# A change to a kernel

A Trainium2 kernel in raw Bass. Each change is traced through the code before it is run; then its result is given, and at the end why.

## The inputs

From the reference program:

~~~python
kernel_name = 'mk_perceiver_d1_seqx_r2_40a6de'
~~~

The reference program's inputs, by name, type and shape:

~~~text
x: float32 [4, 128, 512]
ctx_1024: float32 [4, 2048, 512]
L0_xattn_Wq: float32 [512, 512]
L0_xattn_bq: float32 [512]
L0_xattn_Wk: float32 [512, 512]
L0_xattn_bk: float32 [512]
L0_xattn_Wv: float32 [512, 512]
L0_xattn_bv: float32 [512]
L0_xattn_Wo: float32 [512, 512]
L0_xattn_bo: float32 [512]
L0_attn_Wq: float32 [512, 512]
L0_attn_Wk: float32 [512, 512]
L0_attn_Wv: float32 [512, 512]
L0_attn_Eq: float32 [129, 32]
L0_attn_Ek: float32 [129, 32]
L0_attn_Ev: float32 [129, 32]
L0_ffn_Wq: float32 [512, 512]
L0_ffn_bq: float32 [512]
L0_ffn_Wk: float32 [512, 512]
L0_ffn_bk: float32 [512]
L0_ffn_Wv: float32 [512, 512]
L0_ffn_bv: float32 [512]
L0_ffn_Wp: float32 [512, 512]
L0_ffn_bp: float32 [512]
L0_ffn_Wr: float32 [15, 512]
L0_ffn_br: float32 [15]
L0_ffn_Ws: float32 [2, 512]
L0_ffn_bs: float32 [2]
L0_ffn_temperature: float32 [16, 1, 1]
L0_ffn_query_embedding: float32 [16, 1, 32]
~~~

## The kernel

This version passes the check below. Parts that the changes do not touch are left out, as marked.

~~~python
from contextlib import ExitStack
import concourse.bass as bass
import numpy as np
from concourse import mybir
F32 = mybir.dt.float32
F32R = mybir.dt.float32r
BF16 = mybir.dt.bfloat16
ACT = mybir.ActivationFunctionType
ALU = mybir.AluOpType
AX = mybir.AxisListType
P = 128
B = 4
D = 512
C = D // P
H = 16
HD = D // H
J = P // HD
G = B * C
SK = 2048
T = SK // P
# ... lines 21 to 23 left out
SCALE = float(HD) ** -0.5
def program(nc, a, out):
    with ExitStack() as ctx:
        def sb(name, shape, dt=F32):
            return ctx.enter_context(nc.sbuf_tensor(name, shape, dt))
# ... lines 29 to 31 left out
        blocks = sb("blocks", [P, G, J, P])
        s_buf = sb("s_buf", [P, 2, B * H, P])
        raw = sb("raw", [P, C, D])
        x_hi = sb("x_hi", [P, C, D], F32R)
        x_lo = sb("x_lo", [P, C, D], F32R)
        w_hi = sb("w_hi", [P, 2, C, D], F32R)
        w_lo = sb("w_lo", [P, 2, C, D], F32R)
# ... lines 39 to 51 stand in the diff
        ek_parts = sb("ek_parts", [3 * HD, 3, 2 * P], BF16)
# ... lines 53 to 58 stand in the diff
        temp = sb("temp", [P, H])
        soft = sb("soft", [P, 3, H])
        rmax = sb("rmax", [P, B * H])
        rsum = sb("rsum", [P, B * H])
        rinv = sb("rinv", [P, B * H])
        w_gate = sb("w_gate", [P, C, NG])
# ... lines 65 to 68 left out
        ps = ctx.enter_context(nc.psum_tensor("ps", [P, 8, 512], F32))
# ... lines 70 to 73 left out
        y_ln0, y_ln = v_buf[:, 1], v_buf[:, 0]
# ... lines 75 to 80 left out
        k_parts = as_bf16(s_buf[:, 0, 32:56, :], 3 * 2048).rearrange("p (r c n) -> p r c n", r=3, c=C)
        q_pack = as_bf16(s_buf[:, 0, 0:32, :], 8192)
        k_pack = extra[:, :].bitcast(BF16)
        probs_t = s_buf[:, 1].rearrange("p (g j) q -> p g j q", j=J)
# ... lines 85 to 103 stand in the diff
        def schedule(eng, first, stage, last):
            first()
            stage(0, 0)
            with eng.Fori(0, (T - 4) // 2) as i:
# ... lines 108 to 170 left out
        def _(pe):
            mm = nc.tensor.matmul
            PARTS = ((0, 0), (0, 1), (1, 0))
            x_parts, w_parts = (x_hi, x_lo), (w_hi, w_lo)
            def transposes(y, banks, k):
                for c in range(C):
                    for b in range(B):
                        if c == 0:
                            pe.wait_ge(s["ln_done"], B * k + b + 1)
                        last = nc.tensor.transpose(ps[:, banks + c, b * P:(b + 1) * P], y[:, b, c * P:(c + 1) * P], ident[:])
                    last.then_inc(s["tr_done"], 1)
            def proj_t(slot, bank, done, hg):
                for n, (u, v) in enumerate(PARTS):
                    for c in range(C):
                        last = mm(ps[:, bank, :], w_parts[v][:, slot, c, hg * P:(hg + 1) * P], x_parts[u][:, c, :],
                                  start=n + c == 0, stop=n == 2 and c == C - 1)
                last.then_inc(done, 1)
            def proj_n(slot, bank, done, b):
                for n, (u, v) in enumerate(PARTS):
                    for c in range(C):
                        last = mm(ps[:, bank, :], x_parts[u][:, c, b * P:(b + 1) * P], w_parts[v][:, slot, c, :],
                                  start=n + c == 0, stop=n == 2 and c == C - 1)
                last.then_inc(done, 1)
# ... lines 194 to 200 left out
                pe.wait_ge(s["wsplit_lo"], n + 1)
            def project(t):
                pe.wait_ge(s["ctx_lo"], C * t + C)
# ... lines 204 to 209 stand in the diff
                        proj_n(1, n % 2, s["kv_psum"], n - 4)
            def score(t):
                for g in range(G):
                    b, hg = divmod(g, C)
# ... lines 214 to 219 left out
            def attend(t, p, first=False, final=False):
                for b in range(B):
# ... lines 222 to 226 left out
                    for hg in range(C):
                        for j in range(J):
                            h = hg * J + j
                            last = mm(ps[j * HD:(j + 1) * HD, 4 + b, hg * P:(hg + 1) * P],
                                      v_buf[:, p, b, h * HD:(h + 1) * HD], s_buf[:, p, b * H + h, :],
# ... lines 232 to 238 stand in the diff
                pe.wait_ge(s["wq_in"], 16)
                pe.wait_ge(s["x_hi_done"], C)
                for hg in range(C):
                    for c in range(C):
# ... lines 243 to 249 stand in the diff
                score(t + 1)
                attend(t, p, first=isinstance(t, int) and t == 0)
            def last():
                attend(T - 1, 1, final=True)
# ... lines 254 to 271 left out
            def relative(parts, pack, psum_done, drained):
                for n in range(16):
                    drained(n)
                    for i in range(8):
                        r = 8 * n + i
                        rows = pack[0:3 * HD, :].rearrange("p (n q) -> p n q", q=P)[:, :, r]
# ... lines 278 to 281 left out
            def rk_free(n):
# ... lines 283 to 286 left out
                else:
                    pe.wait_ge(s["rk_evac"], n - 7)
            def rq_free(n):
                if n < 8:
                    pe.wait_ge(s["rk_evac"], 8 + n + 1)
                else:
                    pe.wait_ge(s["rq_evac"], n - 7)
            pe.wait_ge(s["tab_l"], 2)
            pe.wait_ge(s["qpack_in"], 16 * 12)
            relative(ek_parts, q_pack, s["rk_psum"], rk_free)
# ... lines 297 to 332 stand in the diff
            pe.wait_ge(s["ev_in"], 16)
# ... lines 334 to 400 stand in the diff
                last.then_inc(s["g_psum"], 1)
            weight_ready(7)
            for b in range(B):
                pe.wait_ge(s["ot3_lo"], b + 1)
                out_proj(1, b, s["y_psum"], b)
        @block.scalar
        def _(act):
            copy = nc.scalar.copy
# ... lines 409 to 411 left out
            def weight_hi(n):
                act.wait_ge(s["wraw_in"], 16 * (n + 1))
                act.wait_ge(s[WEIGHTS[n][1]], WEIGHTS[n][2])
                copy(w_hi[:, n % 2], raw[:]).then_inc(s["wsplit_hi"], 1)
# ... lines 416 to 421 left out
            def kv_copy(t, p, n):
                act.wait_ge(s["kv_psum"], 8 * t + n + 1)
                if n < 4:
                    if not (isinstance(t, int) and t == 0):
                        act.wait_ge(s["s_psum"], 16 * t)
                    nc.scalar.activation(k_t[:, n, :], ps[:, n % 2, :], ACT.Identity,
                                         bias=cols[:, 1, n:n + 1]).then_inc(s["kv_evac"], 1)
# ... lines 429 to 440 left out
            def exp(t, p, b):
                act.wait_ge(s["sub_done"], 4 * t + b + 1)
                part = s_buf[:, p, b * H:(b + 1) * H, :]
                nc.scalar.activation(part, part, ACT.Exp).then_inc(s["exp_done"], 1)
            def first():
# ... lines 446 to 450 left out
                copy(w_hi[:, 1], wv_raw).then_inc(s["wkv_hi"], 1)
                ln_std(0)
                act.wait_ge(s["cols_in"], 16)
                act.wait_ge(s["tab_l"], 2)
                for n in range(8):
                    kv_copy(0, 0, n)
# ... lines 457 to 462 stand in the diff
                    kv_copy(t + 1, 1 - p, n)
                    if n in (1, 2, 3, 4):
                        exp(t, p, n - 1)
                if isinstance(t, int) and t == 0:
# ... lines 467 to 473 left out
            def split_hi(c, bank):
                copy(x_hi[:, c, :], ps[:, bank, :]).then_inc(s["x_hi_done"], 1)
# ... lines 476 to 503 left out
            for hg in range(C):
                act.wait_ge(s["kr"], hg + 1)
                copy(k_parts[:, 1, hg, :], kf[:, hg, :]).then_inc(s["km"], 1)
            weight_hi(4)
            for b in range(B):
                act.wait_ge(s["v2_psum"], b + 1)
                copy(v_buf[:, 1, b, :], ps[:, b, :]).then_inc(s["v2_evac"], 1)
            weight_hi(5)
            for n in range(16):
# ... lines 513 to 552 stand in the diff
        def _(pool):
            pool.memset(ident[:], 0.0).then_inc(s["ident_done"], 1)
            pool.wait_ge(s["ident_done"], 1)
            pool.affine_select(out=ident[:], in_=ident[:], compare_op=ALU.not_equal, fill=1.0, base=0,
                               pattern=[[-1, P]], channel_multiplier=1).then_inc(s["ident_done"], 1)
# ... lines 558 to 572 left out
            pool.tensor_tensor(x_res[:], x_res[:], bo, ALU.add).then_inc(s["xb_done"], 1)
            pool.wait_ge(s["bv_in"], 16)
            def v_bias(t, p):
                for b in range(B):
                    pool.wait_ge(s["kv_evac"], 8 * t + 4 + b + 1)
                    pool.tensor_tensor(v_buf[:, p, b, :], v_buf[:, p, b, :], bv_all, ALU.add).then_inc(s["v_ready"], 1)
            def ctx_split(t):
                for c in range(C):
                    pool.wait_ge(s["ctx_hi"], C * t + c + 1)
                    pool.tensor_tensor(x_lo[:, c, :], raw[:, c, :], x_hi[:, c, :], ALU.subtract).then_inc(s["ctx_lo"], 1)
# ... lines 583 to 600 stand in the diff
                r = r_all[:, :].rearrange("p (o q) -> p o q", o=1).broadcast_to([P, H, P])
                pool.tensor_tensor(part, part, r, ALU.mult).then_inc(s["attn_pool"], 1)
            def first():
# ... lines 604 to 637 stand in the diff
            def layer_norm(k, ready):
                for b in range(B):
                    ready(b)
                    nc.vector.bn_stats(stats[:, b, :], x_res[:, b, :]).then_inc(s["stats_done"], 1)
                for b in range(B):
                    dve.wait_ge(s["stats_done"], B * k + b + 1)
                    nc.vector.bn_aggr(mean_var[:, b, :], stats[:, b, :]).then_inc(s["mv_done"], 1)
                dve.wait_ge(s["mv_done"], B * (k + 1))
                nc.vector.tensor_scalar(rstd[:], mean_var[:, :, 1], EPS, None, ALU.add).then_inc(s["var_done"], 1)
                dve.wait_ge(s["std_done"], k + 1)
                nc.vector.reciprocal(rstd[:], rstd[:]).then_inc(s["rstd_done"], 1)
                dve.wait_ge(s["rstd_done"], k + 1)
                for b in range(B):
                    y = y_ln0 if k == 0 else y_ln
                    nc.vector.tensor_scalar(y[:, b, :], x_res[:, b, :], mean_var[:, b, 0:1], rstd[:, b:b + 1],
                                            ALU.subtract, ALU.mult).then_inc(s["ln_done"], 1)
            dve.wait_ge(s["wkv_hi"], 1)
            tt(w_lo[:, 0], wk_raw, w_hi[:, 0], ALU.subtract).then_inc(s["wkv_lo"], 1)
            for c in range(C):
                dve.wait_ge(s["ctx_hi"], c + 1)
                tt(x_lo[:, c, :], raw[:, c, :], x_hi[:, c, :], ALU.subtract).then_inc(s["ctx_lo"], 1)
            dve.wait_ge(s["wkv_hi"], 2)
            tt(w_lo[:, 1], wv_raw, w_hi[:, 1], ALU.subtract).then_inc(s["wkv_lo"], 1)
            dve.wait_ge(s["x_in"], 16)
# ... lines 662 to 670 stand in the diff
                                            cols[rows, 0, hg:hg + 1], SCALE, ALU.add, ALU.mult).then_inc(s["q_evac"], 1)
            dve.wait_ge(s["rel_in"], 32)
            tt(eq_rel, eq_rel, ek_rel, ALU.mult).then_inc(s["pos_mul"], 1)
            dve.wait_ge(s["pos_mul"], 1)
            nc.vector.tensor_reduce(pos[:], eq_rel, AX.X, ALU.add).then_inc(s["pos_done"], 1)
            dve.wait_ge(s["small_in"], 48)
            nc.vector.scalar_tensor_tensor(soft[:, 0], temp[:], -1.0, temp[:], ALU.mult, ALU.min).then_inc(s["soft_a"], 1)
            def over_heads(t):
                return t[:, :].rearrange("p (o q) -> p o q", o=1).broadcast_to([P, H, P])
            def maxima(t, p):
                for b in range(B):
                    dve.wait_ge(s["s_evac"], 16 * t + 4 * b + 4)
                    nc.vector.tensor_reduce(m_part[:, b, :], s_buf[:, p, b * H:(b + 1) * H, :].rearrange("p h q -> p q h"),
                                            AX.X, ALU.max).then_inc(s["max_done"], 1)
                dve.wait_ge(s["max_done"], 4 * t + 4)
                nc.vector.tensor_reduce(m_all[:], m_part[:, :, :].rearrange("p b q -> p q b"), AX.X,
                                        ALU.max).then_inc(s["m_ready"], 1)
            def softmax(t, p):
                dve.wait_ge(s["m_ready"], t + 1)
# ... lines 690 to 708 stand in the diff
                    tt(part, part, over_heads(r_all), ALU.mult).then_inc(s["attn_dve"], 1)
            def first():
                maxima(0, 0)
# ... lines 712 to 714 left out
            def last():
                softmax(T - 1, 1)
            schedule(dve, first, stage, last)
            def split_lo(c, bank, n):
                dve.wait_ge(s["x_hi_done"], C * n + c + 1)
                tt(x_lo[:, c, :], ps[:, bank, :], x_hi[:, c, :], ALU.subtract).then_inc(s["x_lo_done"], 1)
# ... lines 721 to 730 stand in the diff
                split_lo(c, 4 + c, 2)
            for hg in range(C):
                dve.wait_ge(s["qh"], hg + 1)
                tt(q_rest[:, hg, :], k_t[:, hg, :], q_parts[:, 0, hg, :], ALU.subtract).then_inc(s["qr"], 1)
            for hg in range(C):
                dve.wait_ge(s["qm"], hg + 1)
                tt(q_parts[:, 2, hg, :], q_rest[:, hg, :], q_parts[:, 1, hg, :], ALU.subtract).then_inc(s["ql"], 1)
            kf = v_buf[:, 0]
            for hg in range(C):
                dve.wait_ge(s["kf_evac"], hg + 1)
                for j in range(J):
                    rows = slice(j * HD, (j + 1) * HD)
# ... lines 743 to 752 left out
            for n in range(16):
                dve.wait_ge(s["rq_psum"], n + 1)
                pm = pos[:, 8 * n:8 * n + 8].rearrange("p (m o) -> p m o", o=1).broadcast_to([P, 8, B * H])
                tt(s_buf[:, 0, :, 8 * n:8 * n + 8].rearrange("p n m -> p m n"),
                   ps[:, n % 8, :].rearrange("p (m n) -> p m n", m=8), pm, ALU.add).then_inc(s["rq_evac"], 1)
            dve.wait_ge(s["rq_evac"], 16)
            def keys(t, b):
                return t[:, b * H:(b + 1) * H].rearrange("p (h o) -> p h o", o=1).broadcast_to([P, H, P])
            lg4 = s_buf[:, 0].rearrange("p (j c b) q -> p j c b q", j=J, c=C)
            for b in range(B):
                for hg in range(C):
                    g = b * C + hg
                    dve.wait_ge(s["lg_psum"], g + 1)
                    part = lg4[:, :, hg, b, :]
                    tt(part, ps[:, g % 8, :].rearrange("p (j m) -> p j m", j=J), part, ALU.add).then_inc(s["lg_done"], 1)
# ... lines 768 to 787 stand in the diff
                    dst = out_t[j * HD:(j + 1) * HD, :, :, i]
                    tt(dst, ev_part[i * HD:(i + 1) * HD, :, :, j], dst, ALU.add).then_inc(s["ot2_done"], 1)
            dve.wait_ge(s["rinv2"], 1)
            for b in range(B):
# ... lines 792 to 836 stand in the diff
                part = ps[:, bank:bank + 4, :].rearrange("p a n -> p (a n)").rearrange("p (h m) -> p h m", m=P)
# ... lines 838 to 857 stand in the diff
            for b in range(B):
                dve.wait_ge(s["g_psum"], b + 1)
                tt(gate[:, b, :], ps[:, 4 + b, 0:NG], b_gate[:], ALU.add).then_inc(s["g_bias"], 1)
            dve.wait_ge(s["g_bias"], B)
            routed, shared = gate[:, :, 0:NR], gate[:, :, NR:NG]
            nc.vector.tensor_reduce(gtmp[:, :, 0], routed, AX.X, ALU.max).then_inc(s["g_max"], 1)
            nc.vector.tensor_reduce(gtmp[:, :, 1], shared, AX.X, ALU.max).then_inc(s["g_max"], 1)
            dve.wait_ge(s["g_max"], 2)
            tt(routed, routed, gtmp[:, :, 0:1].broadcast_to([P, B, NR]), ALU.subtract).then_inc(s["g_sub"], 1)
# ... lines 867 to 929 left out
~~~

## The check

Each version is built for the chip and then run in the instruction-level simulator with its race detector on. The run must end, and the outputs must be finite and agree with the reference within bounds. A version can fail by a data race, a semaphore race, a deadlock, NaN or inf, wrong values, a read of memory that it has not written, or a refusal by the build. The simulator fills memory that was never written with NaN and refuses most reads of bytes that still belong to an earlier tile.

## Change 1, to the kernel above

~~~diff
--- before.py
+++ after.py
@@ -39,13 +39,14 @@
         k_t = sb("k_t", [P, C, D])
         v_buf = sb("v_buf", [P, 2, B, D])
         extra = sb("extra", [P, 4096])
-        pool_tmp = extra[:, 0:2048]
+        pool_tmp = extra[:, 0:1024]
         bv_all = extra[:, 2048:2560]
         bo_all = extra[:, 2560:3072]
         m_part = extra[:, 3072:3584].rearrange("p (b q) -> p b q", b=B)
-        z_part = extra[:, 3584:3968].rearrange("p (n q) -> p n q", n=3)
+        z_part = extra[:, 1024:1536].rearrange("p (n q) -> p n q", n=4)
         ev_rel = extra[:, :].rearrange("p (l d) -> p l d", d=HD)
         bias3 = extra[:, 0:2048].rearrange("p (n e) -> p n e", n=4)
+        z_all = extra[:, 1536:1664]
         ident = sb("ident", [P, P])
         m_all = sb("m_all", [P, P])
         r_all = sb("r_all", [P, P])
@@ -53,6 +54,7 @@
         eq_parts = sb("eq_parts", [3 * HD, 3, 2 * P], BF16)
         pos = sb("pos", [P, P])
         cols = sb("cols", [P, 3, C])
+        bq_scaled = sb("bq_scaled", [P, C])
         stats = sb("stats", [P, B, 6])
         mean_var = sb("mean_var", [P, B, 2])
         rstd = sb("rstd", [P, B])
@@ -85,19 +87,19 @@
         lg = s_buf[:, 0].rearrange("p (n b) q -> p n b q", b=B)
         names = """x_in wq_in wk_in wv_in cols_in bv_in bo_in tab_in ctx_in ctx_hi ctx_lo wkv_hi wkv_lo wraw_in wsplit_hi wsplit_lo
             tab_h tab_r tab_m tab_l x_hi_done x_lo_done rel_in small_in
-            ident_done qzero stats_done mv_done var_done std_done rstd_done ln_done tr_done tr_evac q_psum q_evac xb_done
+            ident_done qzero stats_done mv_done var_done std_done rstd_done ln_done tr_done tr_evac q_psum q_evac q_evac_act bq_done xb_done
             pos_mul pos_done
             kv_psum kv_evac v_ready s_psum s_evac max_done m_ready sub_done exp_done
             sum_dve zadd zmore zpool z_done r_ready attn_dve attn_pool av_done
             ot_evac wo_psum x1_done
             ev_in qpack_in kpack_in qh qr qm ql kf_evac kh kr km kl
             q2_psum q2_evac q2_blocks k2_psum k2_blocks v2_psum v2_evac
-            rk_psum rk_evac rq_psum rq_evac lg_psum lg_done max2 sub2_dve sub2_pool exp2 sum2 rinv2
-            at_psum at_act at_dve av2 ev2 ot2_evac ot2_done back_psum back_mul x2_done
+            rk_psum rk_evac rq_psum rq_evac lg_psum lg_done max2 sub2 exp2 sum2 rinv2
+            at_psum at_done av2 ev2 ot2_evac ot2_done back_psum back_mul x2_done
             soft_a soft_b soft_c soft_d soft_e
             b3_in xp_done
-            q3_psum q3_bias q3_sq q3_ss q3_rt q3_rn q3_a q3_b q3_done q3t_psum q3t_evac k3_psum k3_blocks v3_psum v3_done
-            lg3_psum max3 sub3 exp3 sum3 rinv3 nrm3_dve nrm3_pool at3_psum at3_act at3_dve av3 ot3_evac ot3_hi ot3_lo
+            q3_psum q3_bias q3_sq q3_ss q3_rt q3_rn q3_rsp qe_done q3_a q3_done q3t_psum q3t_evac k3_psum k3_blocks k3_blocks_act v3_psum v3_done
+            lg3_psum max3 sub3 exp3 sum3 rinv3 rb_psum ot3_done at3_psum at3_done av3 ot3_evac ot3_hi ot3_lo
             g_psum g_bias g_max g_sub g_exp g_top g_c1 g_c2 g_c3 g_c4 g_c5 g_c6 y_psum fin_done out_done""".split()
         s = {n: sem(n) for n in names}
         block = ctx.enter_context(nc.Block())
@@ -204,6 +206,8 @@
                 for n in range(8):
                     if n >= 2 or not (isinstance(t, int) and t == 0):
                         pe.wait_ge(s["kv_evac"], 8 * t + n - 1)
+                    if isinstance(t, int) and t == 0 and n % 4 == 0:
+                        pe.wait_ge(s["wkv_lo"], 1 + n // 4)
                     if n < 4:
                         proj_t(0, n % 2, s["kv_psum"], n)
                     else:
@@ -232,7 +236,6 @@
                                       start=first and hg == 0, stop=final and hg == C - 1, skip_group_check=True)
                     last.then_inc(s["av_done"], 1)
             def first():
-                pe.wait_ge(s["wkv_lo"], 2)
                 project(0)
                 pe.wait_ge(s["ident_done"], 2)
                 transposes(y_ln0, 4, 0)
@@ -243,7 +246,8 @@
                         last = mm(ps[:, 4 + hg, :], wq_raw[:, c, hg * P:(hg + 1) * P], x_t0[:, c, :],
                                   start=c == 0, stop=c == C - 1)
                     last.then_inc(s["q_psum"], 1)
-                pe.wait_ge(s["q_evac"], 16)
+                pe.wait_ge(s["q_evac"], 8)
+                pe.wait_ge(s["q_evac_act"], 8)
                 score(0)
             def stage(t, p):
                 project(t + 1)
@@ -297,36 +301,40 @@
             pe.wait_ge(s["kpack_in"], 16 * 12)
             relative(eq_parts, k_pack, s["rq_psum"], rq_free)
             pe.wait_ge(s["k2_blocks"], 16)
+            def logits(b):
+                for hg in range(C):
+                    g = b * C + hg
+                    if g < 4:
+                        pe.wait_ge(s["rq_evac"], 8 + g + 1)
+                    else:
+                        pe.wait_ge(s["lg_done"], g - 3)
+                    for j in range(J):
+                        mm(ps[:, hg, j * P:(j + 1) * P], s_buf[:, 1, (j * C + hg) * B + b, :], ident[:],
+                           start=j == 0, stop=False, is_transpose=True, skip_group_check=True)
+                    mm(ps[:, hg, :], k_t[:, hg, b * P:(b + 1) * P], blocks[:, g].rearrange("p j m -> p (j m)"),
+                       start=False, stop=True, skip_group_check=True).then_inc(s["lg_psum"], 1)
+            def attention_t(b):
+                pe.wait_ge(s["exp2"], b + 1)
+                for hg in range(C):
+                    g = b * C + hg
+                    if g < 4:
+                        pe.wait_ge(s["rq_evac"], 12 + g + 1)
+                    else:
+                        pe.wait_ge(s["at_done"], g - 3)
+                    for j in range(J):
+                        last = nc.tensor.transpose(ps[:, 4 + hg, j * P:(j + 1) * P], lg[:, j * C + hg, b, :], ident[:])
+                    last.then_inc(s["at_psum"], 1)
+            for b in range(B):
+                logits(b)
+            for b in range(B):
+                attention_t(b)
+            pe.wait_ge(s["lg_done"], G)
             for g in range(G):
                 b, hg = divmod(g, C)
-                if g < 8:
-                    pe.wait_ge(s["rq_evac"], 8 + g + 1)
-                else:
-                    pe.wait_ge(s["lg_done"], g - 7)
-                for j in range(J):
-                    mm(ps[:, g % 8, j * P:(j + 1) * P], s_buf[:, 1, (j * C + hg) * B + b, :], ident[:],
-                       start=j == 0, stop=False, is_transpose=True, skip_group_check=True)
-                mm(ps[:, g % 8, :], k_t[:, hg, b * P:(b + 1) * P], blocks[:, g].rearrange("p j m -> p (j m)"),
-                   start=False, stop=True, skip_group_check=True).then_inc(s["lg_psum"], 1)
-            for g in range(G):
-                if g < 4:
-                    pe.wait_ge(s["lg_done"], G)
-                else:
-                    pe.wait_ge(s["at_act"], (g - 4) // 2 + 1) if g % 2 == 0 else pe.wait_ge(s["at_dve"], (g - 4) // 2 + 1)
-                pe.wait_ge(s["exp2"], g // C + 1)
-                b, hg = divmod(g, C)
-                for j in range(J):
-                    last = nc.tensor.transpose(ps[:, g % 4, j * P:(j + 1) * P], lg[:, j * C + hg, b, :], ident[:])
-                last.then_inc(s["at_psum"], 1)
-            for g in range(G):
-                b, hg = divmod(g, C)
-                if g % 2 == 0:
-                    pe.wait_ge(s["at_act"], g // 2 + 1)
-                else:
-                    pe.wait_ge(s["at_dve"], g // 2 + 1)
+                pe.wait_ge(s["at_done"], g + 1)
                 for j in range(J):
                     h = hg * J + j
-                    last = mm(ps[j * HD:(j + 1) * HD, 4 + b, hg * P:(hg + 1) * P], v_buf[:, 1, b, h * HD:(h + 1) * HD],
+                    last = mm(ps[j * HD:(j + 1) * HD, b, hg * P:(hg + 1) * P], v_buf[:, 1, b, h * HD:(h + 1) * HD],
                               probs_t[:, g, j, :], start=hg == 0, stop=hg == C - 1, skip_group_check=True)
                 if hg == C - 1:
                     last.then_inc(s["av2"], 1)
@@ -334,67 +342,80 @@
             for bank in range(4):
                 for n in range(32):
                     l, i = bank * 32 + n, n % 4
-                    last = mm(ps[i * HD:(i + 1) * HD, bank, n // 4 * 64:(n // 4 + 1) * 64], ev_rel[:, l, :],
-                              probs_t[:, :, :, l].rearrange("p g j -> p (g j)"), start=n < 4, stop=n >= 28, skip_group_check=True)
+                    last = mm(ps[i * HD:(i + 1) * HD, 4 + bank, n // 4 * 64:(n // 4 + 1) * 64], ev_rel[:, l, :],
+                              probs_t[:, :, :, l].rearrange("p g j -> p (g j)"), start=n < 4, stop=n >= 28,
+                              skip_group_check=True)
                 last.then_inc(s["ev2"], 1)
-            for b in range(B):
-                pe.wait_ge(s["ot2_done"], 16)
-                for hg in range(C):
-                    last = nc.tensor.transpose(ps[:, 4 + b, hg * P:(hg + 1) * P], k_t[:, b, hg * P:(hg + 1) * P], ident[:])
+            pe.wait_ge(s["ot2_done"], 16)
+            for b in range(B):
+                for hg in range(C):
+                    last = nc.tensor.transpose(ps[:, b, hg * P:(hg + 1) * P], k_t[:, b, hg * P:(hg + 1) * P], ident[:])
                 last.then_inc(s["back_psum"], 1)
-            transposes(y_ln, 0, 2)
+            transposes(y_ln, 4, 2)
             pe.wait_ge(s["x_lo_done"], 3 * C)
             weight_ready(4)
             for b in range(B):
                 pe.wait_ge(s["back_mul"], b + 1)
-                proj_n(0, 4 + b, s["q3_psum"], b)
+                proj_n(0, b, s["q3_psum"], b)
             weight_ready(5)
             for hg in range(C):
-                proj_t(1, hg, s["k3_psum"], hg)
+                proj_t(1, 4 + hg, s["k3_psum"], hg)
             weight_ready(6)
             for b in range(B):
                 pe.wait_ge(s["q3_bias"], b + 1)
-                proj_n(0, 4 + b, s["v3_psum"], b)
-            for c in range(C):
-                pe.wait_ge(s["k3_blocks"], 4 * c + 4)
-                for b in range(B):
-                    pe.wait_ge(s["q3_done"], 1)
-                    last = nc.tensor.transpose(ps[:, c, b * P:(b + 1) * P], s_buf[:, 1, b * C + c, :], ident[:])
-                last.then_inc(s["q3t_psum"], 1)
-            pe.wait_ge(s["q3t_evac"], C)
-            for g in range(G):
-                b, hg = divmod(g, C)
-                if b == 1:
+                proj_n(0, b, s["v3_psum"], b)
+            pe.wait_ge(s["k3_blocks"], 8)
+            pe.wait_ge(s["k3_blocks_act"], 8)
+            for b in range(B):
+                pe.wait_ge(s["q3_done"], b + 1)
+                for c in range(C):
+                    last = nc.tensor.transpose(ps[:, 4 + c, b * P:(b + 1) * P], s_buf[:, 1, b * C + c, :], ident[:])
+            last.then_inc(s["q3t_psum"], 1)
+            def logits3(b):
+                bank = 4 * (b % 2)
+                if b == 0:
                     pe.wait_ge(s["v3_done"], B)
+                    pe.wait_ge(s["q3t_evac"], C)
                 if b >= 2:
                     pe.wait_ge(s["sub3"], b - 1)
-                mm(ps[:, 4 * (b % 2) + hg, :], s_buf[:, 1, 32 + 4 * hg + b, :],
-                   blocks[:, g].rearrange("p j m -> p (j m)"), start=True, stop=True).then_inc(s["lg3_psum"], 1)
-            for g in range(G):
-                if g < 4:
-                    pe.wait_ge(s["sub3"], B)
+                for hg in range(C):
+                    mm(ps[:, bank + hg, :], s_buf[:, 1, 32 + 4 * hg + b, :],
+                       blocks[:, b * C + hg].rearrange("p j m -> p (j m)"), start=True, stop=True).then_inc(s["lg3_psum"], 1)
+            def attention3_t(b):
+                pe.wait_ge(s["exp3"], b + 1)
+                if b < 2:
+                    pe.wait_ge(s["sub3"], b + 3)
                 else:
-                    pe.wait_ge(s["at3_act"] if g % 2 == 0 else s["at3_dve"], (g - 4) // 2 + 1)
-                if g // C < 2:
-                    pe.wait_ge(s["nrm3_dve"], g // C + 1)
-                else:
-                    pe.wait_ge(s["nrm3_pool"], g // C - 1)
-                for j in range(J):
-                    last = nc.tensor.transpose(ps[:, g % 4, j * P:(j + 1) * P], s_buf[:, 0, g * J + j, :], ident[:])
-                last.then_inc(s["at3_psum"], 1)
-            for g in range(G):
-                b, hg = divmod(g, C)
-                pe.wait_ge(s["at3_act"] if g % 2 == 0 else s["at3_dve"], g // 2 + 1)
-                for j in range(J):
-                    h = hg * J + j
-                    last = mm(ps[j * HD:(j + 1) * HD, 4 + b, hg * P:(hg + 1) * P], v_buf[:, 1, b, h * HD:(h + 1) * HD],
-                              probs_t[:, g, j, :], start=hg == 0, stop=hg == C - 1, skip_group_check=True)
-                if hg == C - 1:
-                    last.then_inc(s["av3"], 1)
+                    pe.wait_ge(s["at3_done"], C * (b - 1))
+                for hg in range(C):
+                    g = b * C + hg
+                    for j in range(J):
+                        last = nc.tensor.transpose(ps[:, 4 * (b % 2) + hg, j * P:(j + 1) * P], s_buf[:, 0, g * J + j, :],
+                                                   ident[:])
+                    last.then_inc(s["at3_psum"], 1)
+            for b in range(B):
+                logits3(b)
+            for b in range(B):
+                attention3_t(b)
+            for b in range(B):
+                pe.wait_ge(s["at3_done"], G)
+                for hg in range(C):
+                    for j in range(J):
+                        h = hg * J + j
+                        last = mm(ps[j * HD:(j + 1) * HD, b, hg * P:(hg + 1) * P], v_buf[:, 1, b, h * HD:(h + 1) * HD],
+                                  probs_t[:, b * C + hg, j, :], start=hg == 0, stop=hg == C - 1, skip_group_check=True)
+                last.then_inc(s["av3"], 1)
+            for b in range(B):
+                pe.wait_ge(s["rinv3"], b + 1)
+                for hg in range(C):
+                    h = b * H + hg * J
+                    r = rinv[:, h:h + J].rearrange("p (j o) -> p j o", o=1).broadcast_to([P, J, HD])
+                    last = mm(ps[:, 4 + b, hg * P:(hg + 1) * P], r, ident[:], start=hg == 0, stop=hg == C - 1,
+                              skip_group_check=True)
+                last.then_inc(s["rb_psum"], 1)
             pe.wait_ge(s["small_in"], 48)
             for b in range(B):
-                pe.wait_ge(s["ot3_evac"], b + 1)
-                pe.wait_ge(s["ot3_hi"], b + 1)
+                pe.wait_ge(s["ot3_done"], b + 1)
                 for hg in range(C):
                     last = mm(ps[:, 4 + b, 0:NG], k_t[:, b, hg * P:(hg + 1) * P], w_gate[:, hg, :],
                               start=hg == 0, stop=hg == C - 1)
@@ -457,6 +478,15 @@
                 for c in range(C):
                     act.wait_ge(s["tr_done"], c + 1)
                     copy(x_t0[:, c, :], ps[:, 4 + c, :]).then_inc(s["x_hi_done"], 1)
+                act.wait_ge(s["qzero"], 1)
+                act.wait_ge(s["bq_done"], 1)
+                for hg in range(C):
+                    act.wait_ge(s["q_psum"], hg + 1)
+                    for j in range(J // 2, J):
+                        rows = slice(j * HD, (j + 1) * HD)
+                        nc.scalar.activation(blocks[rows, hg::C, j, :], ps[rows, 4 + hg, :].rearrange("p (b q) -> p b q", b=B),
+                                             ACT.Identity, bias=bq_scaled[rows, hg:hg + 1],
+                                             scale=SCALE).then_inc(s["q_evac_act"], 1)
                 s_copy(0, 0)
             def stage(t, p):
                 for n in range(8):
@@ -513,40 +543,67 @@
                 act.wait_ge(s["rk_psum"], n + 1)
                 copy(s_buf[:, 1, :, 8 * n:8 * n + 8].rearrange("p n l -> p l n"),
                      ps[:, n % 8, :].rearrange("p (l n) -> p l n", l=8)).then_inc(s["rk_evac"], 1)
-            for b in range(B):
-                act.wait_ge(s["sub2_dve"] if b < 2 else s["sub2_pool"], b % 2 + 1)
+            def exp2(b):
+                act.wait_ge(s["sub2"], b + 1)
                 part = lg[:, :, b, :]
                 nc.scalar.activation(part, part, ACT.Exp, scale=SCALE).then_inc(s["exp2"], 1)
-            for g in range(0, G, 2):
-                act.wait_ge(s["at_psum"], g + 1)
-                copy(probs_t[:, g, :, :], ps[:, g % 4, :]).then_inc(s["at_act"], 1)
+            def at_copy(b):
+                for hg in range(C):
+                    act.wait_ge(s["at_psum"], C * b + hg + 1)
+                    copy(probs_t[:, C * b + hg, :, :], ps[:, 4 + hg, :]).then_inc(s["at_done"], 1)
+            exp2(0)
+            exp2(1)
+            exp2(2)
+            act.wait_ge(s["lg_psum"], G)
+            at_copy(0)
+            at_copy(1)
+            exp2(3)
+            at_copy(2)
+            at_copy(3)
             for b in range(B):
                 act.wait_ge(s["av2"], b + 1)
-                copy(k_t[:, b, :], ps[:, 4 + b, :]).then_inc(s["ot2_evac"], 1)
+                copy(k_t[:, b, :], ps[:, b, :]).then_inc(s["ot2_evac"], 1)
             ln_std(2)
             for c in range(C):
                 act.wait_ge(s["tr_done"], 2 * C + c + 1)
-                split_hi(c, c)
+                split_hi(c, 4 + c)
+            weight_hi(6)
             act.wait_ge(s["q3_bias"], B)
             nc.scalar.activation(s_buf[:, 1, 16:32, :], s_buf[:, 1, 0:16, :], ACT.Square).then_inc(s["q3_sq"], 1)
             act.wait_ge(s["q3_ss"], 1)
             nc.scalar.activation(rsum[:], rsum[:], ACT.Sqrt).then_inc(s["q3_rt"], 1)
-            weight_hi(6)
+            for hg in range(C):
+                act.wait_ge(s["k3_psum"], hg + 1)
+                for j in range(J // 2, J):
+                    rows = slice(j * HD, (j + 1) * HD)
+                    nc.scalar.activation(blocks[rows, hg::C, j, :], ps[rows, 4 + hg, :].rearrange("p (b q) -> p b q", b=B),
+                                         ACT.Identity, bias=cols[rows, 2, hg:hg + 1]).then_inc(s["k3_blocks_act"], 1)
             weight_hi(7)
+            act.wait_ge(s["q3t_psum"], 1)
             for c in range(C):
-                act.wait_ge(s["q3t_psum"], c + 1)
-                copy(s_buf[:, 1, 32 + 4 * c:36 + 4 * c, :], ps[:, c, :]).then_inc(s["q3t_evac"], 1)
-            for b in range(B):
+                copy(s_buf[:, 1, 32 + 4 * c:36 + 4 * c, :], ps[:, 4 + c, :]).then_inc(s["q3t_evac"], 1)
+            def exp3(b):
                 act.wait_ge(s["sub3"], b + 1)
                 part = s_buf[:, 0, b * H:(b + 1) * H, :]
                 nc.scalar.activation(part, part, ACT.Exp, scale=SCALE).then_inc(s["exp3"], 1)
-            for g in range(0, G, 2):
-                act.wait_ge(s["at3_psum"], g + 1)
-                copy(probs_t[:, g, :, :], ps[:, g % 4, :]).then_inc(s["at3_act"], 1)
+            def at3_copy(b):
+                for hg in range(C):
+                    act.wait_ge(s["at3_psum"], C * b + hg + 1)
+                    copy(probs_t[:, C * b + hg, :, :], ps[:, 4 * (b % 2) + hg, :]).then_inc(s["at3_done"], 1)
+            exp3(0)
+            exp3(1)
+            exp3(2)
+            act.wait_ge(s["lg3_psum"], G)
+            at3_copy(0)
+            exp3(3)
+            for b in range(1, B):
+                at3_copy(b)
             for b in range(B):
                 act.wait_ge(s["av3"], b + 1)
-                copy(k_t[:, b, :], ps[:, 4 + b, :]).then_inc(s["ot3_evac"], 1)
-                copy(x_hi[:, b, :], ps[:, 4 + b, :]).then_inc(s["ot3_hi"], 1)
+                copy(k_t[:, b, :], ps[:, b, :]).then_inc(s["ot3_evac"], 1)
+            for b in range(B):
+                act.wait_ge(s["ot3_done"], b + 1)
+                copy(x_hi[:, b, :], k_t[:, b, :]).then_inc(s["ot3_hi"], 1)
             act.wait_ge(s["g_sub"], 2)
             nc.scalar.activation(gate[:], gate[:], ACT.Exp).then_inc(s["g_exp"], 1)
         @block.gpsimd
@@ -583,18 +640,18 @@
             def weight_lo(n):
                 pool.wait_ge(s["wsplit_hi"], n + 1)
                 pool.tensor_tensor(w_lo[:, n % 2], raw[:], w_hi[:, n % 2], ALU.subtract).then_inc(s["wsplit_lo"], 1)
-            def sum_half(t, p):
+            def sum_last(t, p):
                 pool.wait_ge(s["exp_done"], 4 * t + 4)
                 acc = pool_tmp.rearrange("p (h q) -> p h q", q=P)
-                pool.tensor_tensor(acc, s_buf[:, p, 2 * H:3 * H, :], s_buf[:, p, 3 * H:4 * H, :],
-                                   ALU.add).then_inc(s["zadd"], 1)
-                for n, w in enumerate((8, 4, 2)):
-                    pool.wait_ge(s["zadd"], 4 * t + n + 1)
+                part = s_buf[:, p, 3 * H:4 * H, :]
+                pool.tensor_tensor(acc, part[:, 0:8], part[:, 8:16], ALU.add).then_inc(s["zadd"], 1)
+                for n, w in enumerate((4, 2)):
+                    pool.wait_ge(s["zadd"], 3 * t + n + 1)
                     pool.tensor_tensor(acc[:, 0:w], acc[:, 0:w], acc[:, w:2 * w], ALU.add).then_inc(s["zadd"], 1)
-                pool.wait_ge(s["zadd"], 4 * t + 4)
+                pool.wait_ge(s["zadd"], 3 * t + 3)
                 if not (isinstance(t, int) and t == 0):
-                    pool.wait_ge(s["z_done"], 2 * t)
-                pool.tensor_tensor(z_part[:, 2], acc[:, 0], acc[:, 1], ALU.add).then_inc(s["zpool"], 1)
+                    pool.wait_ge(s["z_done"], t)
+                pool.tensor_tensor(z_part[:, 3], acc[:, 0], acc[:, 1], ALU.add).then_inc(s["zpool"], 1)
             def normalise(t, p):
                 pool.wait_ge(s["r_ready"], t + 1)
                 part = s_buf[:, p, 3 * H:4 * H, :]
@@ -604,34 +661,28 @@
                 ctx_split(1)
                 v_bias(0, 0)
             def stage(t, p):
-                sum_half(t, p)
+                sum_last(t, p)
                 normalise(t, p)
                 if not (isinstance(t, int) and t == T - 2):
                     ctx_split(t + 2)
                 v_bias(t + 1, 1 - p)
             def last():
                 weight_lo(0)
-                sum_half(T - 1, 1)
+                sum_last(T - 1, 1)
                 normalise(T - 1, 1)
             schedule(pool, first, stage, last)
             for n in range(1, 6):
                 weight_lo(n)
-            for b in (2, 3):
-                pool.wait_ge(s["max2"], b + 1)
-                part = lg[:, :, b, :]
-                m = rmax[:, b * H:(b + 1) * H].rearrange("p (h o) -> p h o", o=1).broadcast_to([P, H, P])
-                pool.tensor_tensor(part, part, m, ALU.subtract).then_inc(s["sub2_pool"], 1)
             pool.wait_ge(s["ln_done"], 3 * B)
             pool.wait_ge(s["b3_in"], 16)
             bp = bias3[:, 3:4, :].broadcast_to([P, B, D])
             pool.tensor_tensor(x_res[:], x_res[:], bp, ALU.add).then_inc(s["xp_done"], 1)
+            pool.wait_ge(s["soft_d"], 1)
+            qe = bias3[:, 1, :].rearrange("p (h d) -> p h d", h=H)
+            pool.tensor_tensor(qe, qe, soft[:, 0, :].rearrange("p (h o) -> p h o", o=1).broadcast_to([P, H, HD]),
+                               ALU.mult).then_inc(s["qe_done"], 1)
             weight_lo(6)
             weight_lo(7)
-            for b in (2, 3):
-                pool.wait_ge(s["rinv3"], b + 1)
-                part = s_buf[:, 0, b * H:(b + 1) * H, :]
-                r = rinv[:, b * H:(b + 1) * H].rearrange("p (h o) -> p h o", o=1).broadcast_to([P, H, P])
-                pool.tensor_tensor(part, part, r, ALU.mult).then_inc(s["nrm3_pool"], 1)
         @block.vector
         def _(dve):
             tt = nc.vector.tensor_tensor
@@ -662,9 +713,10 @@
             layer_norm(0, lambda b: None)
             dve.wait_ge(s["qzero"], 1)
             dve.wait_ge(s["cols_in"], 16)
+            nc.vector.tensor_scalar(bq_scaled[:], cols[:, 0, :], SCALE, None, ALU.mult).then_inc(s["bq_done"], 1)
             for hg in range(C):
                 dve.wait_ge(s["q_psum"], hg + 1)
-                for j in range(J):
+                for j in range(J // 2):
                     rows = slice(j * HD, (j + 1) * HD)
                     nc.vector.tensor_scalar(blocks[rows, hg::C, j, :],
                                             ps[rows, 4 + hg, :].rearrange("p (b q) -> p b q", b=B),
@@ -690,19 +742,18 @@
                 for b in range(B):
                     part = s_buf[:, p, b * H:(b + 1) * H, :]
                     tt(part, part, over_heads(m_all), ALU.subtract).then_inc(s["sub_done"], 1)
-                for b in range(2):
+                for b in range(3):
                     dve.wait_ge(s["exp_done"], 4 * t + b + 1)
                     nc.vector.tensor_reduce(z_part[:, b, :], s_buf[:, p, b * H:(b + 1) * H, :].rearrange("p h q -> p q h"),
                                             AX.X, ALU.add).then_inc(s["sum_dve"], 1)
-                dve.wait_ge(s["sum_dve"], 2 * t + 2)
-                tt(z_part[:, 0], z_part[:, 0], z_part[:, 1], ALU.add).then_inc(s["z_done"], 1)
-                dve.wait_ge(s["z_done"], 2 * t + 1)
+                dve.wait_ge(s["sum_dve"], 3 * t + 3)
                 dve.wait_ge(s["zpool"], t + 1)
-                tt(z_part[:, 0], z_part[:, 0], z_part[:, 2], ALU.add).then_inc(s["z_done"], 1)
-                dve.wait_ge(s["z_done"], 2 * t + 2)
+                nc.vector.tensor_reduce(z_all[:], z_part.rearrange("p b q -> p q b"), AX.X,
+                                        ALU.add).then_inc(s["z_done"], 1)
+                dve.wait_ge(s["z_done"], t + 1)
                 if not (isinstance(t, int) and t == 0):
                     dve.wait_ge(s["attn_pool"], t)
-                nc.vector.reciprocal(r_all[:], z_part[:, 0]).then_inc(s["r_ready"], 1)
+                nc.vector.reciprocal(r_all[:], z_all[:]).then_inc(s["r_ready"], 1)
                 dve.wait_ge(s["r_ready"], t + 1)
                 for b in range(3):
                     part = s_buf[:, p, b * H:(b + 1) * H, :]
@@ -721,10 +772,11 @@
             for b in range(B):
                 split_lo(b, 4 + b, 1)
             dve.wait_ge(s["xb_done"], 1)
-            for b in range(B):
+            def residual1(b):
                 dve.wait_ge(s["wo_psum"], b + 1)
                 tt(x_res[:, b, :], ps[:, b, :], x_res[:, b, :], ALU.add).then_inc(s["x1_done"], 1)
-            layer_norm(1, lambda b: dve.wait_ge(s["x1_done"], b + 1))
+                dve.wait_ge(s["x1_done"], b + 1)
+            layer_norm(1, residual1)
             dve.wait_ge(s["soft_c"], 1)
             nc.vector.scalar_tensor_tensor(soft[:, 0], temp[:], 0.0, soft[:, 2], ALU.max, ALU.add).then_inc(s["soft_d"], 1)
             for c in range(C):
@@ -768,20 +820,16 @@
                 dve.wait_ge(s["lg_done"], C * (b + 1))
                 part = lg[:, :, b, :]
                 nc.vector.tensor_reduce(rmax[:, b * H:(b + 1) * H], part, AX.X, ALU.max).then_inc(s["max2"], 1)
-                if b < 2:
-                    dve.wait_ge(s["max2"], b + 1)
-                    tt(part, part, keys(rmax, b), ALU.subtract).then_inc(s["sub2_dve"], 1)
+                dve.wait_ge(s["max2"], b + 1)
+                tt(part, part, keys(rmax, b), ALU.subtract).then_inc(s["sub2"], 1)
             for b in range(B):
                 dve.wait_ge(s["exp2"], b + 1)
                 nc.vector.tensor_reduce(rsum[:, b * H:(b + 1) * H], lg[:, :, b, :], AX.X, ALU.add).then_inc(s["sum2"], 1)
             dve.wait_ge(s["sum2"], B)
             nc.vector.reciprocal(rinv[:], rsum[:]).then_inc(s["rinv2"], 1)
-            for g in range(1, G, 2):
-                dve.wait_ge(s["at_psum"], g + 1)
-                nc.vector.tensor_copy(probs_t[:, g, :, :], ps[:, g % 4, :].rearrange("p (j q) -> p j q", j=J)).then_inc(s["at_dve"], 1)
             dve.wait_ge(s["ot2_evac"], B)
             dve.wait_ge(s["ev2"], 4)
-            ev_part = ps[:, 0:4, :].rearrange("p a n -> p (a n)").rearrange("p (q g j) -> p g q j", g=G, j=J)
+            ev_part = ps[:, 4:8, :].rearrange("p a n -> p (a n)").rearrange("p (q g j) -> p g q j", g=G, j=J)
             out_t = k_t[:, :, :].rearrange("p b (c q i) -> p (b c) q i", c=C, i=4)
             for i in range(4):
                 for j in range(J):
@@ -792,45 +840,46 @@
                 dve.wait_ge(s["back_psum"], b + 1)
                 r = rinv[:, b * H:(b + 1) * H].rearrange("p (j c o) -> p c j o", j=J, o=1).broadcast_to([P, C, J, HD])
                 tt(v_buf[:, 0, b, :].rearrange("p (c j d) -> p c j d", c=C, j=J),
-                   ps[:, 4 + b, :].rearrange("p (c j d) -> p c j d", c=C, j=J), r, ALU.mult).then_inc(s["back_mul"], 1)
-            for b in range(B):
+                   ps[:, b, :].rearrange("p (c j d) -> p c j d", c=C, j=J), r, ALU.mult).then_inc(s["back_mul"], 1)
+            def residual2(b):
                 dve.wait_ge(s["back_mul"], b + 1)
                 tt(x_res[:, b, :], x_res[:, b, :], v_buf[:, 0, b, :], ALU.add).then_inc(s["x2_done"], 1)
-            layer_norm(2, lambda b: dve.wait_ge(s["x2_done"], b + 1))
+                dve.wait_ge(s["x2_done"], b + 1)
+            layer_norm(2, residual2)
             for c in range(C):
-                split_lo(c, c, 3)
+                split_lo(c, 4 + c, 3)
             dve.wait_ge(s["b3_in"], 16)
             q3 = s_buf[:, 1, 0:16, :].rearrange("p (b a) n -> p b (a n)", b=B)
+            q3h = s_buf[:, 1, 0:16, :].rearrange("p a n -> p (a n)").rearrange("p (n d) -> p n d", d=HD)
+            sq = s_buf[:, 1, 16:32, :].rearrange("p a n -> p (a n)").rearrange("p (n d) -> p n d", d=HD)
             for b in range(B):
                 dve.wait_ge(s["q3_psum"], b + 1)
-                tt(q3[:, b, :], ps[:, 4 + b, :], bias3[:, 0, :], ALU.add).then_inc(s["q3_bias"], 1)
-            for hg in range(C):
-                dve.wait_ge(s["k3_psum"], hg + 1)
-                for j in range(J):
-                    rows = slice(j * HD, (j + 1) * HD)
-                    nc.vector.tensor_scalar(blocks[rows, hg::C, j, :],
-                                            ps[rows, hg, :].rearrange("p (b q) -> p b q", b=B),
-                                            cols[rows, 2, hg:hg + 1], None, ALU.add).then_inc(s["k3_blocks"], 1)
+                tt(q3[:, b, :], ps[:, b, :], bias3[:, 0, :], ALU.add).then_inc(s["q3_bias"], 1)
             dve.wait_ge(s["q3_sq"], 1)
-            sq = s_buf[:, 1, 16:32, :].rearrange("p a n -> p (a n)").rearrange("p (n d) -> p n d", d=HD)
             nc.vector.tensor_reduce(rsum[:], sq, AX.X, ALU.add).then_inc(s["q3_ss"], 1)
-            for b in range(B):
-                dve.wait_ge(s["v3_psum"], b + 1)
-                tt(v_buf[:, 1, b, :], ps[:, 4 + b, :], bias3[:, 2, :], ALU.add).then_inc(s["v3_done"], 1)
             dve.wait_ge(s["q3_rt"], 1)
             nc.vector.reciprocal(rinv[:], rsum[:]).then_inc(s["q3_rn"], 1)
             dve.wait_ge(s["q3_rn"], 1)
-            q3h = s_buf[:, 1, 0:16, :].rearrange("p a n -> p (a n)").rearrange("p (n d) -> p n d", d=HD)
-            tt(q3h, q3h, rinv[:, :].rearrange("p (n o) -> p n o", o=1).broadcast_to([P, B * H, HD]),
-               ALU.mult).then_inc(s["q3_a"], 1)
-            dve.wait_ge(s["q3_a"], 1)
-            tt(q3, q3, bias3[:, 1:2, :].broadcast_to([P, B, D]), ALU.add).then_inc(s["q3_b"], 1)
-            dve.wait_ge(s["q3_b"], 1)
-            dve.wait_ge(s["soft_d"], 1)
+            r = rinv[:, :].rearrange("p (b h) -> p b h", b=B)
+            tt(r, r, soft[:, 0:1, :].broadcast_to([P, B, H]), ALU.mult).then_inc(s["q3_rsp"], 1)
+            for hg in range(C):
+                dve.wait_ge(s["k3_psum"], hg + 1)
+                for j in range(J // 2):
+                    rows = slice(j * HD, (j + 1) * HD)
+                    nc.vector.tensor_scalar(blocks[rows, hg::C, j, :],
+                                            ps[rows, 4 + hg, :].rearrange("p (b q) -> p b q", b=B),
+                                            cols[rows, 2, hg:hg + 1], None, ALU.add).then_inc(s["k3_blocks"], 1)
+            dve.wait_ge(s["q3_rsp"], 1)
+            dve.wait_ge(s["qe_done"], 1)
             for b in range(B):
                 dst = q3h[:, b * H:(b + 1) * H, :]
-                last = tt(dst, dst, soft[:, 0, :].rearrange("p (h o) -> p h o", o=1).broadcast_to([P, H, HD]), ALU.mult)
-            last.then_inc(s["q3_done"], 1)
+                tt(dst, dst, rinv[:, b * H:(b + 1) * H].rearrange("p (h o) -> p h o", o=1).broadcast_to([P, H, HD]),
+                   ALU.mult).then_inc(s["q3_a"], 1)
+                dve.wait_ge(s["q3_a"], b + 1)
+                tt(q3[:, b, :], q3[:, b, :], bias3[:, 1, :], ALU.add).then_inc(s["q3_done"], 1)
+            for b in range(B):
+                dve.wait_ge(s["v3_psum"], b + 1)
+                tt(v_buf[:, 1, b, :], ps[:, b, :], bias3[:, 2, :], ALU.add).then_inc(s["v3_done"], 1)
             for b in range(B):
                 dve.wait_ge(s["lg3_psum"], C * (b + 1))
                 bank = 4 * (b % 2)
@@ -838,20 +887,16 @@
                 nc.vector.tensor_reduce(rmax[:, b * H:(b + 1) * H], part, AX.X, ALU.max).then_inc(s["max3"], 1)
                 dve.wait_ge(s["max3"], b + 1)
                 tt(s_buf[:, 0, b * H:(b + 1) * H, :], part, keys(rmax, b), ALU.subtract).then_inc(s["sub3"], 1)
-            for b in (2, 3, 0, 1):
-                n = (2, 3, 0, 1).index(b)
+            for b in range(B):
                 dve.wait_ge(s["exp3"], b + 1)
                 nc.vector.tensor_reduce(rsum[:, b * H:(b + 1) * H], s_buf[:, 0, b * H:(b + 1) * H, :], AX.X,
                                         ALU.add).then_inc(s["sum3"], 1)
-                dve.wait_ge(s["sum3"], n + 1)
+                dve.wait_ge(s["sum3"], b + 1)
                 nc.vector.reciprocal(rinv[:, b * H:(b + 1) * H], rsum[:, b * H:(b + 1) * H]).then_inc(s["rinv3"], 1)
-            for b in range(2):
-                dve.wait_ge(s["rinv3"], 3 + b)
-                part = s_buf[:, 0, b * H:(b + 1) * H, :]
-                tt(part, part, keys(rinv, b), ALU.mult).then_inc(s["nrm3_dve"], 1)
-            for g in range(1, G, 2):
-                dve.wait_ge(s["at3_psum"], g + 1)
-                nc.vector.tensor_copy(probs_t[:, g, :, :], ps[:, g % 4, :].rearrange("p (j q) -> p j q", j=J)).then_inc(s["at3_dve"], 1)
+            for b in range(B):
+                dve.wait_ge(s["ot3_evac"], b + 1)
+                dve.wait_ge(s["rb_psum"], b + 1)
+                tt(k_t[:, b, :], k_t[:, b, :], ps[:, 4 + b, :], ALU.mult).then_inc(s["ot3_done"], 1)
             for b in range(B):
                 dve.wait_ge(s["ot3_hi"], b + 1)
                 tt(x_lo[:, b, :], k_t[:, b, :], x_hi[:, b, :], ALU.subtract).then_inc(s["ot3_lo"], 1)
~~~

### Trace

1. Hunks in diff order.
 - `extra` re-cut: `pool_tmp` 0:1024, `z_part` 1024:1536 with four rows, `z_all` 1536:1664. New tile `bq_scaled`, 16 bytes a partition.
 - Semaphore list: `q_evac_act`, `bq_done`, `sub2`, `at_done`, `at3_done`, `q3_rsp`, `qe_done`, `k3_blocks_act`, `rb_psum`, `ot3_done` in; per-engine halves and `q3_b` out.
 - PE `project`/`first`: the `wkv_lo` wait moves to n = 0 and 4; `q_evac` 16 becomes 8 plus `q_evac_act` 8.
 - PE second attention: `logits(b)` in banks `hg`, `attention_t(b)` in banks `4 + hg`, products in banks `b`, `ev2` in 4..7, back transposes in 0..3.
 - PE third attention: `q3`, `k3`, `v3` and transposes change banks; rinv is broadcast by matmul into banks 4..7.
 - ACT: half of the `blocks` writes, all `probs_t` copies, exps reordered.
 - Pool: `sum_last` for head block 3 only; `sub2`/`nrm3` halves removed; `qe` product added.
 - DVE: `bq_scaled`, three sums and one reduce, fused residuals, `sub2` for all b, third attention reordered.

2. `wkv_lo`. DVE increments it to 1 after `w_lo[:, 0]` and to 2 after `w_lo[:, 1]`. PE at t = 0 waits 1 at n = 0 (`proj_t(0, ...)`, slot 0) and 2 at n = 4 (`proj_n(1, ...)`, slot 1). Each lo part follows its hi part through `dve.wait_ge(s["wkv_hi"], ...)`. Closed.

3. First softmax sums. `acc` is 8 x 128 = 1024 floats, so it fits `pool_tmp`. Pool at t = 0: `zadd` 1, wait 1, 2, wait 2, 3, wait 3, then `z_part[:, 3]`. At t = 5 the waits are 16, 17, 18, and 15 increments precede them: agreed. Is `z_part[:, 3]` overwritten while the previous reduce reads it? `pool.wait_ge(s["z_done"], t)` closes it. DVE waits `sum_dve` 3t+3 and `zpool` t+1 before the reduce, and `z_done` t+1 before the reciprocal. `z_all` is rewritten only after DVE's `r_ready` wait of the trip before. The ranges 0:1664 stay below `bv_all` at 2048.

4. Query evacuation. DVE handles j = 0, 1 for four hg: 8 increments of `q_evac`. ACT handles j = 2, 3: 8 of `q_evac_act`. PE waits 8 and 8. ACT computes SCALE*x + SCALE*bias, and DVE computes (x + bias)*SCALE, the same value. `bq_scaled` is written under `bq_done`, which ACT waits for. Do both engines collide in bank 4 + hg? DVE reads partitions 0..63 and ACT 64..127. The Trainium skill's page "PSUM — Partial Sum Buffer" says that different quadrants of one bank run clean. Any other waiter of `q_evac` would lie in omitted lines; none is printed.

5. Second logits, producer side. PE writes `ps[:, hg, ...]` for every b. For g = 0..3 it waits `rq_evac` 9..12, which frees banks 0..3 (n = 8..11). For g = 4 it waits `lg_done` 1, for g = 15 `lg_done` 12. So (g: bank) is 0:0, 3:3, 4:0, 7:3, 8:0, 12:0, 15:3.

6. Second logits, consumer side. Does DVE read the same banks? The printed line before the `-768` hunk is `tt(part, ps[:, g % 8, :].rearrange("p (j m) -> p j m", j=J), part, ALU.add).then_inc(s["lg_done"], 1)`. The hunk before it ends in the `split_lo(b, 4 + b, 1)` region, and the offset is 52 after that hunk (721,10 to 772,11) and at the next one (768 to 820), so nothing between is altered. DVE therefore reads g = 0..3 from banks 0..3, g = 4..7 from banks 4..7, g = 8..11 from 0..3, and g = 12..15 from 4..7. For b = 1 and b = 3 it reads banks into which no logits were put.

7. What b = 1 reads. Banks 4..7 then hold `rq` results n = 12..15, which DVE has already drained; `dve.wait_ge(s["rq_evac"], 16)` orders that. `attention_t(0)` cannot have started, because PE's program must first pass `logits(3)`, whose g = 15 waits `lg_done` 12. These reads are ordered but stale: finite and wrong.

8. What b = 3 reads, against PE's next writes. DVE's g = 12 read of bank 4 waits `lg_psum` 13. PE, after g = 15 (which needed only `lg_done` 12, that is g = 11), goes into `attention_t(0)`. It waits `exp2` 1 and, for g = 0, `rq_evac` 13, then writes `ps[:, 4 + hg, ...]`, bank 4. `exp2` 1 needs only `sub2` 1, from b = 0. No wait there covers `lg_done` 13..16; `pe.wait_ge(s["lg_done"], G)` stands only after all four `attention_t` calls.

9. Can some other chain order those? DVE after g = 11 still runs the b = 2 max and subtract, and then g = 12. PE may meanwhile issue g = 12..15 and the transposes for bank 4. The two accesses touch the same partitions and bank, one a TensorE write and the other a VectorE read. ACT's `at_copy(0)` waits `lg_psum` G and `at_psum`, so it does not hold PE back before these writes. The pair (PE write bank 4, DVE read bank 4 at g = 12) is unordered, and likewise banks 5..7 for g = 13..15. The PSUM page of the Trainium skill also describes such same-bank overlap as a collision.

10. Remaining places, briefly. The products into banks 0..3 follow `lg_done` G, and each waits `at_done` g+1. `ev2` into banks 4..7 follows `at_done` 16. Third-attention logits wait `v3_done`, `q3t_evac` and `sub3`; DVE's printed `bank = 4 * (b % 2)` agrees with `logits3`. `k3_blocks` 8 and `k3_blocks_act` 8 match their loops. `qe_done` precedes the `bias3[:, 1]` read.

11. Forecast. The fault is the unchanged `g % 8` on DVE against `hg` on PE. It gives stale values for b = 1 on every schedule, but these show only when outputs are compared at the end. Before that, the b = 3 reads of banks 4..7 have no order against the transposes of `attention_t(0)`, and the race detector meets that pair during the run. A data race is expected first, with wrong values as the alternative.

Verdict before the run: it fails with a data race (chance of passing: 4 in 100).

### Result

The version was refused by the build.

~~~text
AssertionError: matmul: the stationary operand (lhsT) lowers to [[64, 128], [1, 4], [0, 32]], which must be a [K, M] pattern with exactly one free dimension (got 3 dims including the partition dim); slice or rearrange lhsT so its free dims merge (the compiler back end: "RHS AP can only have one free dimension")
  line 972, in kernel: program(nc, aps, out)
  line 172, in program: @block.tensor
  line 413, in _: last = mm(ps[:, 4 + b, hg * P:(hg + 1) * P], r, ident[:], start=hg == 0, stop=hg == C - 1,
~~~

## Trying a fix

The message refuses the stationary operand `r` of the new `rb_psum` matmul. `rinv[:, h:h + J]`, broadcast to `[P, J, HD]`, lowers to [64, 128] for the partitions, [1, 4] for J and [0, 32] for HD. Steps 1 and 0 cannot merge, so two free dimensions remain where one is allowed. The change introduced this product. A repair needs one free dimension and the same `[P, P]` result: one matmul per `j`, with `rinv` column `h` repeated 32 times, into its own 32 partitions. That needs no new tile and follows the `av3` loop's quadrant and start pattern. The build stopped before the fault of trace steps 5 to 8: DVE reads `g % 8` while `logits` writes `hg`. That reader must take bank `hg`, so it is mended too.

~~~diff
--- before.py
+++ after.py
@@ -409,8 +409,9 @@
                 pe.wait_ge(s["rinv3"], b + 1)
                 for hg in range(C):
-                    h = b * H + hg * J
-                    r = rinv[:, h:h + J].rearrange("p (j o) -> p j o", o=1).broadcast_to([P, J, HD])
-                    last = mm(ps[:, 4 + b, hg * P:(hg + 1) * P], r, ident[:], start=hg == 0, stop=hg == C - 1,
-                              skip_group_check=True)
+                    for j in range(J):
+                        h = b * H + hg * J + j
+                        last = mm(ps[j * HD:(j + 1) * HD, 4 + b, hg * P:(hg + 1) * P],
+                                  rinv[:, h:h + 1].broadcast_to([P, HD]), ident[:],
+                                  start=hg == 0, stop=hg == C - 1, skip_group_check=True)
                 last.then_inc(s["rb_psum"], 1)
             pe.wait_ge(s["small_in"], 48)
@@ -817,5 +818,5 @@
                     dve.wait_ge(s["lg_psum"], g + 1)
                     part = lg4[:, :, hg, b, :]
-                    tt(part, ps[:, g % 8, :].rearrange("p (j m) -> p j m", j=J), part, ALU.add).then_inc(s["lg_done"], 1)
+                    tt(part, ps[:, hg, :].rearrange("p (j m) -> p j m", j=J), part, ALU.add).then_inc(s["lg_done"], 1)
                 dve.wait_ge(s["lg_done"], C * (b + 1))
                 part = lg[:, :, b, :]
~~~

Each stationary operand is now 128 partitions by one free dimension of 32, and four quadrants fill the bank as before. `rb_psum` still rises once per `b`, on the last matmul. With DVE on bank `hg`, the `lg_done` g - 3 wait guards each reuse, and `attention_t` has banks 4 to 7 alone. Risks are a refusal of the step of 0, and waiters in left-out lines whose counts the change altered. The rest of the order recounts cleanly, so passing is likelier than not. Chance of passing: 77 in 100.

The patched version passed the check.

The pass confirms that a stationary operand of 128 partitions by 32 columns at step 0 is accepted, and that the outputs agree; the patched version was not run on a chip. The patch cures the fault for the check and keeps the change, adding no wait. It gives up only the single matmul per `hg`: 64 small ones replace 16. The `hg` bank edit was not tested alone, so the run does not prove its need.

## Why change 1 failed

The message itself states the rule that decides the case: lhsT must be a [K, M] pattern "with exactly one free dimension". Before the change no such operand existed: DVE and Pool scaled the probabilities themselves, with `rinv` broadcast as an elementwise operand, and the printed matmuls took plain slices as stationary operands.

For the second mismatch the rule is that the reader must name the bank that its semaphore reports as written. Both sides used `g % 8` before; the change moved only PE.

On a chip. The build refuses this version, so no program exists and nothing reaches a chip.

The trace in hindsight. No step tested the operand of the `rb_psum` matmul. Step 1 only named it, "rinv is broadcast by matmul into banks 4..7", and step 10 did not take it up. The shape could be counted from the printed `rinv` tile and `.broadcast_to([P, J, HD])`; that lhsT refuses it is stated by the message.

Steps 6 to 9 found a second mismatch that holds by the printed lines: DVE's `ps[:, g % 8, :]` against PE's `ps[:, hg, :]`. The patched version mends it together with the first, so the stale values and the race forecast from it were never run. Step 11 ranked the faults by run order and left out the build, which comes before both.

To carry over. When a change feeds a matmul's stationary operand a rearranged or broadcast view, write out its step and count pairs and see whether the free dimensions merge into one. A step-0 broadcast inside a step-1 dimension does not.
